# A change to a kernel

A Trainium2 kernel in Tile for eight cores. Each change is traced through the code before it is run; then its result is given, and at the end why.

## The inputs

From the reference program:

~~~python
kernel_name = 'mk_hybrid_d1_jaxref_r4_f88e99'
~~~

The reference program's inputs, by name, type and shape, before any split over the cores:

~~~text
L0_attn_a_x: bfloat16 [8, 1024, 256]
L0_attn_a_ln_w: bfloat16 [256]
L0_attn_a_ln_b: bfloat16 [256]
L0_attn_a_Wq: bfloat16 [256, 256]
L0_attn_a_Wk: bfloat16 [256, 256]
L0_attn_a_Wv: bfloat16 [256, 512]
L0_attn_a_Wg: bfloat16 [256, 512]
L0_attn_a_g_norm_w: bfloat16 [128]
L0_attn_a_Wo: bfloat16 [512, 256]
L0_attn_b_wq: bfloat16 [256, 256]
L0_attn_b_bq: bfloat16 [256]
L0_attn_b_wk: bfloat16 [256, 256]
L0_attn_b_bk: bfloat16 [256]
L0_attn_b_wv: bfloat16 [256, 256]
L0_attn_b_bv: bfloat16 [256]
L0_attn_b_wo: bfloat16 [256, 256]
L0_attn_b_bo: bfloat16 [256]
L0_attn_b_rel_bias: bfloat16 [32, 16]
L0_ffn_W_r: bfloat16 [256, 256]
L0_ffn_W_k: bfloat16 [256, 256]
L0_ffn_W_v: bfloat16 [256, 256]
L0_ffn_mu_r: bfloat16 [256]
L0_ffn_mu_k: bfloat16 [256]
~~~

## The kernel

This version passes the check below.

~~~python
import contextlib
import ml_dtypes
import numpy as np
import concourse.bass as bass
from concourse import mybir
from concourse.libnrt import PhysicalAddress
from concourse.replica_groups import (
    get_dma_mask_from_physical,
    logical_to_physical_core_id,
)
BF = mybir.dt.bfloat16
F32 = mybir.dt.float32
ACT = mybir.ActivationFunctionType
ALU = mybir.AluOpType
EPS = 1e-5
L_MIN, L_MAX = 1e-30, 1e30
T, D, NB = 1024, 256, 8
bf16 = ml_dtypes.bfloat16
def input_shard_spec():
    return {"L0_attn_a_x": (("core_a", "core_b", "hbm"), None, None)}
def _tables():
    p = np.arange(128)
    t = np.arange(T)
    d = p % 64
    inv = 1.0 / 10000.0 ** (np.arange(0, 64, 2, dtype=np.float64) / 64)
    ang = t[None, :] * inv[d % 32][:, None]
    sign = np.where(d < 32, -1.0, 1.0)[:, None]
    cos, sin = np.cos(ang), np.sin(ang) * sign
    cs = np.zeros((128, NB, 2, 4, 128))
    for s in range(4):
        pair = s % 2
        h = 2 * pair + p // 64
        g = np.log(1.0 - 2.0 ** (-5.0 - h))[:, None] * (t[None, :] + 1)
        w = np.exp(g) * 64**-0.5 if s < 2 else np.exp(-g)
        cs[:, :, 0, s, :] = (cos * w).reshape(128, NB, 128)
        cs[:, :, 1, s, :] = (sin * w).reshape(128, NB, 128)
    ident = np.eye(128)
    flip = np.eye(128)[::-1]
    causal = (p[None, :] >= p[:, None]).astype(np.float64)
    same = (p[:, None] // 32 == p[None, :] // 32) * (p[:, None] % 32 < 16).astype(np.float64)
    pick = same * (p[:, None] % 32 < 16) * (p[None, :] % 32 == 16)
    ones = np.ones((128, 1))
    n = np.arange(384) - 127
    bucket = np.where(
        n < 16,
        np.maximum(n, 0),
        np.minimum(
            31,
            16
            + (
                np.log(np.maximum(n, 1).astype(np.float32) / np.float32(16))
                / np.float32(np.log(128 / 16))
                * np.float32(16)
            ).astype(np.int32),
        ),
    )
    oneh = np.zeros((128, 384 + 128))
    oneh[bucket, np.arange(384)] += 1.0
    oneh[31, :384] -= 1.0
    oneh[0, 384:] += 1.0
    oneh[31, 384:] -= 1.0
    const = np.concatenate([ident, causal, flip, same, pick, oneh, ones, np.ones((128, 4))], axis=1)
    return cs.astype(bf16), const.astype(bf16)
def kernel(tc, ins, outs):
    nc = tc.nc
    v, g, a, pe, sp = nc.vector, nc.gpsimd, nc.scalar, nc.tensor, nc.sync
    out = outs[0]
    cs_np, const_np = _tables()
    cs_d = nc.inline_tensor(cs_np.reshape(128, -1), name="rope_tab")
    const_d = nc.inline_tensor(const_np, name="const_tab")
    NC_ = const_np.shape[1]
    kc_d = nc.dram_tensor("standin_scratch", [4, 128], BF)
    toep_d = nc.dram_tensor("toep_scratch", [16, 384], BF)
    blog_d = nc.dram_tensor("log_bias_scratch", [16, 384], F32)
    groups = [list(range(8))]
    with (
        tc.sbuf_pool(name="const", bufs=1) as cp,
        tc.sbuf_pool(name="state", bufs=1) as st,
        tc.sbuf_pool(name="ovl", bufs=1) as ov,
        tc.sbuf_pool(name="work", bufs=3) as wk,
        tc.sbuf_pool(name="probs", bufs=5) as pr,
        tc.psum_pool(name="pacc", bufs=1) as pacc,
    ):
        banks = contextlib.ExitStack()
        P = {
            "s": banks.enter_context(tc.psum_pool(name="psa", bufs=3)),
            "r": banks.enter_context(tc.psum_pool(name="pre", bufs=2)),
            "f": banks.enter_context(tc.psum_pool(name="pff", bufs=1)),
            "q": banks.enter_context(tc.psum_pool(name="pqq", bufs=1)),
        }
        x_all = st.tile([128, NB, D], BF, name="x_all")
        x_in = ins["L0_attn_a_x"][0].rearrange("(n p) d -> p n d", p=128)
        const = cp.tile([128, NC_], BF, name="const")
        cs = ov.tile([128, NB, 2, 4, 128], BF, name="cs", offset=16384)
        cs_src = cs_d[:].rearrange("p (n c s t) -> p n c s t", n=NB, c=2, s=4)
        def wload(name, kt, n, off=None):
            if off is None:
                t_ = cp.tile([128, kt, n], BF, name=name)
            else:
                t_ = ov.tile([128, kt, n], BF, name=name, offset=off)
            sp.dma_start(t_[:], ins[name].rearrange("(k p) n -> p k n", p=128))
            return t_
        vrow = ov.tile([16, 128], BF, name="vrow", offset=7168)
        brow = cp.tile([128, 4, 32], BF, name="brow")
        g.memset(brow[:], 0.0)
        relb = cp.tile([128, 16], BF, name="relb")
        g.memset(relb[:], 0.0)
        sp.dma_start(x_all[:, 0:2], x_in[:, 0:2])
        sp.dma_start(const[:, 0:256], const_d[:, 0:256])
        wq = wload("L0_attn_a_Wq", 2, 256)
        wk_ = wload("L0_attn_a_Wk", 2, 256)
        vecs = [("L0_attn_a_ln_w", 2), ("L0_attn_a_ln_b", 2), ("L0_ffn_mu_r", 2), ("L0_ffn_mu_k", 2), ("L0_attn_a_g_norm_w", 1)]
        row = 0
        for nm, k in vecs:
            sp.dma_start(vrow[row:row + k, :], ins[nm].rearrange("(k p) -> k p", p=128))
            row += k
        sp.dma_start(cs[:, 0], cs_src[:, 0])
        wv = wload("L0_attn_a_Wv", 2, 512)
        wg = wload("L0_attn_a_Wg", 2, 512)
        sp.dma_start(cs[:, 1], cs_src[:, 1])
        raw = {}
        def rload(i, nm):
            raw[nm] = wload(nm, 2, 256, off=1024 * i)
        sp.dma_start(const[:, 256:NC_], const_d[:, 256:NC_])
        sp.dma_start(relb[0:32, :], ins["L0_attn_b_rel_bias"][:, :])
        rload(0, "L0_ffn_W_r")
        rload(1, "L0_ffn_W_k")
        rload(2, "L0_ffn_W_v")
        wo_r = wload("L0_attn_a_Wo", 4, 256)
        rload(3, "L0_attn_b_wk")
        rload(4, "L0_attn_b_wq")
        for i, nm in enumerate(["L0_attn_b_bq", "L0_attn_b_bk"]):
            sp.dma_start(brow[4 * i:4 * i + 4, :, 0:16], ins[nm].rearrange("(g r i) -> g r i", g=4, r=4))
        sp.dma_start(brow[4:8, :, 16], const_d[4:8, 1153:1157])
        sp.dma_start(x_all[:, 2:8], x_in[:, 2:8])
        sp.dma_start(cs[:, 2:4], cs_src[:, 2:4])
        rload(5, "L0_attn_b_wv")
        bvb = cp.tile([128, 256], BF, name="bvb")
        bob = cp.tile([128, 256], BF, name="bob")
        sp.dma_start(bvb[:], ins["L0_attn_b_bv"][:].partition_broadcast(128))
        sp.dma_start(bob[:], ins["L0_attn_b_bo"][:].partition_broadcast(128))
        rload(6, "L0_attn_b_wo")
        sp.dma_start(cs[:, 4:8], cs_src[:, 4:8])
        ident = const[:, 0:128]
        causal = const[:, 128:256]
        flip = const[:, 256:384]
        same = const[:, 384:512]
        pick = const[:, 512:640]
        oneh = const[:, 640:1024]
        oneh0 = const[:, 1024:1152]
        onec = const[:, 1152:1153]
        wqr = cp.tile([128, 2, 256], BF, name="wqr")
        wkr = cp.tile([128, 2, 256], BF, name="wkr")
        for src, dst, cp_ in ((wq, wqr, a.copy), (wk_, wkr, g.tensor_copy)):
            sv = src[:].rearrange("p k (h e) -> p (k h) e", e=64)
            dv = dst[:].rearrange("p k (h e) -> p (k h) e", e=64)
            cp_(dv[:, :, 0:32], sv[:, :, 32:64])
            cp_(dv[:, :, 32:64], sv[:, :, 0:32])
        psw = pacc.tile([128, 16], BF, name="ps_vecs", tag="acc")
        pe.transpose(psw[:, 0:9], vrow[0:9, :], ident[0:9, 0:9])
        vf = cp.tile([128, 16], F32, name="vf")
        v.tensor_copy(vf[:, 0:9], psw[:, 0:9])
        lnwf, lnbf, gnwf = vf[:, 0:2], vf[:, 2:4], vf[:, 8:9]
        muf = vf[:, 4:8]
        nmuf = vf[:, 9:13]
        wo_s = wo_r
        bqk = cp.tile([128, 8], BF, name="bqk")
        def setup_scales():
            v.tensor_scalar(nmuf, muf, -1.0, 1.0, ALU.mult, ALU.add)
            v.tensor_scalar(wo_s[:], wo_r[:], gnwf, 0.5, ALU.mult, ALU.mult)
        def setup_bqk():
            ps = pacc.tile([128, 8], BF, name="ps_bqk", tag="acc")
            pe.transpose(ps[:], brow[0:8].rearrange("g r i -> g (r i)"), ident[0:8, 0:8])
            v.tensor_copy(bqk[:], ps[:])
        def wtrans(nm, key):
            ps = pacc.tile([128, 4, 128], BF, name="ps_tr", tag="acc")
            r_ = raw[nm]
            for kt in range(2):
                for dt_ in range(2):
                    pe.transpose(ps[:, kt * 2 + dt_, :], r_[:, dt_, kt * 128:kt * 128 + 128], ident)
            return ps
        def wplain(nm, scale=None):
            ps = wtrans(nm, nm)
            t_ = cp.tile([128, 2, 256], BF, name="T" + nm)
            src = ps[:].rearrange("p (k d) e -> p k (d e)", k=2)
            if scale is None:
                a.copy(t_[:], src)
            else:
                v.tensor_scalar(t_[:], src, scale, None, ALU.mult)
            return t_
        def wslot(nm):
            ps = wtrans(nm, nm)
            t_ = cp.tile([128, 2, 16, 32], BF, name="S" + nm)
            v.memset(t_[:].rearrange("p k h e -> p (k h e)").bitcast(F32), 0.0)
            a.copy(t_[:, :, :, 0:16], ps[:].rearrange("p (k d) (h e) -> p k (d h) e", k=2, e=16))
            return t_
        def setup_standin():
            sqw = wk.tile([128, 2, 512], BF, name="sqw", bufs=1)
            wf = W["bk"][:].rearrange("p k h e -> p k (h e)")
            a.activation(sqw[:], wf, ACT.Square)
            ps = pacc.tile([128, 4], F32, name="ps_kn", tag="acc")
            for gi in range(4):
                for kt in range(2):
                    pe.matmul(ps[:, gi:gi + 1], lhsT=sqw[:, kt, gi * 128:gi * 128 + 128], rhs=onec, start=(kt == 0), stop=(kt == 1))
            bsq = wk.tile([128, 4], F32, name="bsq", bufs=1)
            v.tensor_tensor(bsq[:], bqk[:, 4:8], bqk[:, 4:8], ALU.mult)
            nsq = wk.tile([128, 4], BF, name="nsq", bufs=1)
            v.tensor_tensor(nsq[:], ps[:], bsq[:], ALU.add)
            ps2 = pacc.tile([128, 4], F32, name="ps_kn2", tag="acc")
            pe.matmul(ps2[:], lhsT=same, rhs=nsq[:], start=True, stop=True)
            yield
            ks = wk.tile([128, 4], F32, name="ks", bufs=1)
            v.tensor_copy(ks[:], ps2[:])
            kr_ = wk.tile([128, 4], F32, name="krms", bufs=1)
            g.tensor_tensor(kr_[:], ks[:], phalf[:], ALU.pow)
            kb_ = wk.tile([128, 4], BF, name="krmsb", bufs=1)
            v.tensor_scalar(kb_[:], kr_[:], -2.3 / 3.19, None, ALU.mult)
            v.tensor_tensor(Wc[:], pick.unsqueeze(1).to_broadcast([128, 4, 128]), kb_[:].unsqueeze(2).to_broadcast([128, 4, 128]), ALU.mult)
            kcol = wk.tile([128, 4], BF, name="kcol", bufs=1)
            v.tensor_scalar(kcol[:], kr_[:], 1.15 / 3.19, None, ALU.mult)
            yield
            pst = pacc.tile([4, 128], BF, name="ps_kc", tag="acc")
            pe.transpose(pst[:], kcol[:], ident)
            krow = wk.tile([4, 128], BF, name="krow", bufs=1)
            v.tensor_copy(krow[:], pst[:])
            sp.dma_start(kc_d[:], krow[:])
            kbc = wk.tile([128, 16], BF, name="kbc", bufs=1)
            kcv = kc_d[:].rearrange("g (r i) -> (g r) i", i=32)[:, 0]
            sp.dma_start(kbc[:], kcv.partition_broadcast(128))
            wsum = wk.tile([128, 2, 16], F32, name="wsum", bufs=1)
            v.tensor_reduce(wsum[:], W["bq"][:, :, :, 0:16], axis=mybir.AxisListType.X, op=ALU.add)
            v.tensor_tensor(W["bq"][:, :, :, 16], wsum[:], kbc[:].unsqueeze(1).to_broadcast([128, 2, 16]), ALU.mult)
        def wshift(nm, m):
            ps = wtrans(nm, nm)
            ta = cp.tile([128, 2, 256], BF, name="A" + nm)
            tb_ = cp.tile([128, 2, 256], BF, name="B" + nm)
            src = ps[:].rearrange("p (k d) e -> p k (d e)", k=2)
            for kt in range(2):
                v.tensor_scalar(ta[:, kt], src[:, kt], muf[:, m * 2 + kt:m * 2 + kt + 1], None, ALU.mult)
                v.tensor_scalar(tb_[:, kt], src[:, kt], nmuf[:, m * 2 + kt:m * 2 + kt + 1], None, ALU.mult)
            return ta, tb_
        nhalf = cp.tile([128, 4], F32, name="nhalf")
        v.memset(nhalf[:], -0.5)
        phalf = cp.tile([128, 4], F32, name="phalf")
        v.memset(phalf[:], 0.5)
        Wc = cp.tile([128, 4, 128], BF, name="Wc")
        ET = cp.tile([128, 16, 2, 128], BF, name="ET")
        e0 = cp.tile([128, 16], BF, name="e0")
        blog0 = cp.tile([128, 16], F32, name="blog0")
        def setup_bias():
            psv = pacc.tile([16, 384], F32, name="ps_vec", tag="acc")
            pe.matmul(psv[:], lhsT=relb[:], rhs=oneh, start=True, stop=True)
            vec = wk.tile([16, 384], BF, name="vec", bufs=1)
            a.activation(vec[:], psv[:], ACT.Exp)
            sp.dma_start(toep_d[:], vec[:])
            vlog = wk.tile([16, 384], F32, name="vlog", bufs=1)
            a.copy(vlog[:], psv[:])
            sp.dma_start(blog_d[:], vlog[:])
            rev = ov.tile([128, 16, 256], BF, name="rev", offset=8192)
            td = toep_d[:]
            sp.dma_start(rev[:], bass.AP(tensor=td.tensor, offset=0, ap=[[1, 128], [384, 16], [1, 256]]))
            ps0 = pacc.tile([128, 16], F32, name="ps_e0", tag="acc")
            pe.matmul(ps0[:], lhsT=oneh0, rhs=relb[:], start=True, stop=True)
            a.activation(e0[:], ps0[:], ACT.Exp)
            v.tensor_copy(blog0[:], ps0[:])
            return rev
        def flip_bias_():
            rev = W["rev"]
            for i in range(8):
                psf = pacc.tile([128, 2, 2, 128], F32, name="ps_flip", tag="acc")
                pe.matmul(psf[:].rearrange("p a b c -> p (a b c)"), lhsT=flip, rhs=rev[:, 2 * i:2 * i + 2, :].rearrange("p a b -> p (a b)"), start=True, stop=True)
                for j in range(2):
                    a.copy(ET[:, 2 * i:2 * i + 2, j, :], psf[:, :, 1 - j, :])
                yield
        xlT = [st.tile([128, 2, 1 + T], BF, name=f"xlT{i}") for i in range(2)]
        for t_ in xlT:
            g.memset(t_[:, :, 0:1], 0.0)
        KT = st.tile([128, 4, T], BF, name="KT")
        Qc = st.tile([128, 4, T], BF, name="Qc")
        Qr = [st.tile([128, 16, 128], BF, name=f"Qr{i}") for i in range(2)]
        for i, t_ in enumerate(Qr):
            (v if i % 2 else g).memset(t_[:].rearrange("p h t -> p (h t)").bitcast(F32), 0.0)
        accS = st.tile([128, NB, 272], F32, name="accS")
        Vp = st.tile([128, NB, 16, 17], BF, name="Vp")
        Vf = st.tile([128, NB, 16, 17], BF, name="Vf")
        S32 = st.tile([128, 2, 128], F32, name="S32")
        Sb = [st.tile([128, 2, 128], BF, name=f"Sb{i}") for i in range(4)]
        qm = [st.tile([128, 2, 2, 128], BF, name=f"qm{i}") for i in range(4)]
        for t_ in qm:
            g.memset(t_[:], 0.0)
        g.memset(Vp[:, :, :, 16:17], 1.0)
        yout = st.tile([128, NB, D], BF, name="yout")
        def ln_stats(src):
            st6 = wk.tile([128, 6], F32, name="st6")
            mv = wk.tile([128, 2], F32, name="mv")
            v.bn_stats(st6[:], src)
            v.bn_aggr(mv[:], st6[:])
            return mv
        def norm_T(src, k, pool):
            st6 = wk.tile([128, 2, 6], F32, name="st6p")
            mv = wk.tile([128, 2, 2], F32, name="mvp")
            for i in range(k):
                v.bn_stats(st6[:, i], src[:, i])
            for i in range(k):
                v.bn_aggr(mv[:, i], st6[:, i])
            ve = wk.tile([128, 2], F32, name="vep")
            r_ = wk.tile([128, 2], F32, name="rrp")
            v.tensor_scalar(ve[:, 0:k], mv[:, 0:k, 1], EPS, None, ALU.add)
            g.tensor_tensor(r_[:, 0:k], ve[:, 0:k], nhalf[:, 0:k], ALU.pow)
            xn = wk.tile([128, 2, 256], BF, name="xn", bufs=2)
            ps = P[pool].tile([128, 2, 2, 128], BF, name="ps_nT", tag="ps")
            for i in range(k):
                v.tensor_scalar(xn[:, i], src[:, i], mv[:, i, 0:1], r_[:, i:i + 1], ALU.subtract, ALU.mult)
                for kt in range(2):
                    pe.transpose(ps[:, kt, i, :], xn[:, i, kt * 128:kt * 128 + 128], ident)
            return ps
        x2b = st.tile([128, NB, D], F32, name="x2b")
        shift = st.tile([128, NB], F32, name="shift")
        def retention(n, x1):
            xt = x_all[:, n, :]
            early = n < 4
            rp, tg_ = (P["s"], "s") if n < 2 else (P["r"], "ps")
            mv = ln_stats(xt)
            ve = wk.tile([128, 2], F32, name="ve2")
            rr = wk.tile([128, 2], F32, name="rr2")
            v.tensor_scalar(ve[:, 0:1], mv[:, 1:2], EPS, None, ALU.add)
            v.tensor_scalar(ve[:, 1:2], mv[:, 1:2], 1.0 + EPS, EPS * EPS, ALU.mult, ALU.add)
            g.tensor_tensor(rr[:], ve[:], nhalf[:, 0:2], ALU.pow)
            nn = wk.tile([128, 256], BF, name="nn")
            v.tensor_scalar(nn[:], xt, mv[:, 0:1], rr[:, 1:2], ALU.subtract, ALU.mult)
            psn = rp.tile([128, 2, 128], BF, name="ps_nn", tag=tg_)
            for kt in range(2):
                pe.transpose(psn[:, kt, :], nn[:, kt * 128:kt * 128 + 128], ident)
            r1 = wk.tile([128, 1], F32, name="r1")
            v.tensor_scalar(r1[:], rr[:, 0:1], 1.0, None, ALU.add)
            v.tensor_tensor(shift[:, n:n + 1], mv[:, 0:1], rr[:, 0:1], ALU.mult)
            nT = wk.tile([128, 2, 128], BF, name="nT", bufs=4)
            for kt in range(2):
                a.activation(nT[:, kt, :], psn[:, kt, :], ACT.Identity, bias=lnbf[:, kt:kt + 1], scale=lnwf[:, kt:kt + 1])
            yield
            psq = rp.tile([128, 4, 128], F32, name="ps_q", tag=tg_)[:]
            psr = rp.tile([128, 4, 128], F32, name="ps_r", tag=tg_)[:]
            for ps, w0, w1 in ((psq, wq, wk_), (psr, wqr, wkr)):
                for s in range(4):
                    w = w0 if s < 2 else w1
                    for kt in range(2):
                        pe.matmul(ps[:, s, :], lhsT=w[:, kt, (s % 2) * 128:(s % 2) * 128 + 128], rhs=nT[:, kt, :], start=(kt == 0), stop=(kt == 1))
            rcs = wk.tile([128, 2, 4, 128], BF, name="rcs", bufs=2)
            rc, rs = rcs[:, 0], rcs[:, 1]
            if early:
                a.copy(rc, psq)
                a.copy(rs, psr)
                v.tensor_tensor(rcs[:], rcs[:], cs[:, n], ALU.mult)
            else:
                v.tensor_tensor(rc[:], psq, cs[:, n, 0], ALU.mult)
                v.tensor_tensor(rs[:], psr, cs[:, n, 1], ALU.mult)
            kT = wk.tile([128, 2, 128], BF, name="kT", bufs=4)
            v.tensor_tensor(kT[:], rc[:, 2:4], rs[:, 2:4], ALU.add)
            qmt = qm[n % 4]
            v.tensor_tensor(qmt[0:64, :, 0, :], rc[0:64, 0:2], rs[0:64, 0:2], ALU.add)
            v.tensor_tensor(qmt[64:128, :, 1, :], rc[64:128, 0:2], rs[64:128, 0:2], ALU.add)
            yield
            psv = rp.tile([128, 512], F32, name="ps_v", tag=tg_)[:]
            psg = rp.tile([128, 512], F32, name="ps_g", tag=tg_)[:]
            for kt in range(2):
                pe.matmul(psv, lhsT=nT[:, kt, :], rhs=wv[:, kt, :], start=(kt == 0), stop=(kt == 1))
            vb = wk.tile([128, 512], BF, name="vb", bufs=4)
            a.copy(vb[:], psv)
            for kt in range(2):
                pe.matmul(psg, lhsT=nT[:, kt, :], rhs=wg[:, kt, :], start=(kt == 0), stop=(kt == 1))
            tg = wk.tile([128, 512], BF, name="tg", bufs=4)
            a.activation(tg[:], psg, ACT.Tanh, scale=0.5)
            sg = tg
            v.scalar_tensor_tensor(sg[:], tg[:], 1.0, psg, ALU.add, ALU.mult)
            yield
            if n < NB - 1:
                psk = rp.tile([128, 2, 128], BF, name="ps_k", tag=tg_)
                for pair in range(2):
                    pe.transpose(psk[:, pair, :], kT[:, pair, :], ident)
                kt_ = wk.tile([128, 2, 128], BF, name="ktok")
                v.tensor_copy(kt_[:], psk[:])
                psm = rp.tile([128, 2, 128], F32, name="ps_m", tag=tg_)
                for h_ in range(4):
                    o_ = 64 * (h_ % 2)
                    pe.matmul(psm[o_:o_ + 64, h_ // 2, :], lhsT=kt_[:, h_ // 2, o_:o_ + 64], rhs=vb[:, h_ * 128:h_ * 128 + 128], start=True, stop=True)
                if n == 0:
                    v.tensor_copy(S32[:], psm[:])
                else:
                    v.tensor_tensor(S32[:], psm[:], S32[:], ALU.add)
                a.copy(Sb[(n + 1) % 4][:], S32[:])
            yield
            psa = rp.tile([128, 4, 128], F32, name="ps_a", tag=tg_)
            for pair in range(2):
                pe.matmul(psa[:, 2 * pair:2 * pair + 2, :].rearrange("p a b -> p (a b)"), lhsT=kT[:, pair, :], rhs=qmt[:, pair].rearrange("p a b -> p (a b)"), start=True, stop=True)
            am = wk.tile([128, 4, 128], BF, name="am")
            v.tensor_tensor(am[:], psa[:], causal.unsqueeze(1).to_broadcast([128, 4, 128]), ALU.mult)
            pso = rp.tile([128, 4, 128], F32, name="ps_o", tag=tg_)
            for h_ in range(4):
                pe.matmul(pso[:, h_, :], lhsT=am[:, h_, :], rhs=vb[:, h_ * 128:h_ * 128 + 128], start=True, stop=(n == 0))
                if n > 0:
                    pe.matmul(pso[:, h_, :], lhsT=qmt[:, h_ // 2, h_ % 2, :], rhs=Sb[n % 4][:, h_ // 2, :], start=False, stop=True)
            yield
            ss = wk.tile([128, 4], F32, name="ss")
            sq = wk.tile([128, 512], BF, name="sq", bufs=1)
            for h_ in range(4):
                a.activation(sq[:, h_ * 128:h_ * 128 + 128], pso[:, h_, :], ACT.Square, scale=128.0**-0.5, accum_out=ss[:, h_:h_ + 1])
            sse = wk.tile([128, 4], F32, name="sse")
            ro = wk.tile([128, 4], F32, name="ro")
            v.tensor_scalar(sse[:], ss[:], EPS, None, ALU.add)
            g.tensor_tensor(ro[:], sse[:], nhalf[:], ALU.pow)
            og = wk.tile([128, 4, 128], BF, name="og")
            v.tensor_tensor(og[:].rearrange("p a b -> p (a b)"), pso[:].rearrange("p a b -> p (a b)"), sg[:], ALU.mult)
            ogn = og
            g.tensor_tensor(ogn[:], og[:], ro[:].unsqueeze(2).to_broadcast([128, 4, 128]), ALU.mult)
            yield
            pst = rp.tile([128, 4, 128], BF, name="ps_ot", tag=tg_)
            for h_ in range(4):
                pe.transpose(pst[:, h_, :], ogn[:, h_, :], ident)
            oT = wk.tile([128, 4, 128], BF, name="oT")
            (a.copy if early else v.tensor_copy)(oT[:], pst[:])
            yield
            psy = rp.tile([128, 256], F32, name="ps_y", tag=tg_)
            for h_ in range(4):
                pe.matmul(psy[:], lhsT=oT[:, h_, :], rhs=wo_s[:, h_, :], start=(h_ == 0), stop=(h_ == 3))
            v.scalar_tensor_tensor(x1, xt, r1[:, 0:1], psy[:], ALU.mult, ALU.add)
            yield
        def ffn(n, k, xin, which, dst):
            ps = norm_T(xin, k, "f")
            xT = xlT[which]
            lo = n * 128
            v.tensor_copy(xT[:, :, 1 + lo:1 + lo + k * 128].rearrange("p a (b t) -> p a b t", t=128), ps[:, :, 0:k])
            yield
            psr = P["f"].tile([128, 2, 256], F32, name="ps_r", tag="ps")
            for i in range(k):
                for j, (w, o_) in enumerate(((W["ra"], 1), (W["rb"], 0))):
                    for kt in range(2):
                        b0 = lo + o_ + i * 128
                        pe.matmul(psr[:, i], lhsT=xT[:, kt, b0:b0 + 128], rhs=w[:, kt, :], start=(j == 0 and kt == 0), stop=(j == 1 and kt == 1))
            tr = wk.tile([128, 2, 256], BF, name="tr", bufs=2)
            a.activation(tr[:, 0:k], psr[:, 0:k], ACT.Tanh, scale=0.5)
            yield
            psk = P["f"].tile([128, 2, 256], F32, name="ps_fk", tag="ps")
            kr = wk.tile([128, 2, 256], BF, name="kr", bufs=2)
            kw = k * 128
            for dt_ in range(2):
                for j, (w, o_) in enumerate(((W["ka"], 1), (W["kb"], 0))):
                    for kt in range(2):
                        pe.matmul(psk[:, dt_, 0:kw], lhsT=w[:, kt, dt_ * 128:dt_ * 128 + 128], rhs=xT[:, kt, lo + o_:lo + o_ + kw], start=(j == 0 and kt == 0), stop=(j == 1 and kt == 1))
            a.activation(kr[:, :, 0:kw], psk[:, :, 0:kw], ACT.Relu)
            v.tensor_tensor(kr[:, :, 0:kw], kr[:, :, 0:kw], kr[:, :, 0:kw], ALU.mult)
            yield
            psv = P["f"].tile([128, 2, 256], F32, name="ps_fv", tag="ps")
            for i in range(k):
                for dt_ in range(2):
                    pe.matmul(psv[:, i], lhsT=kr[:, dt_, i * 128:i * 128 + 128], rhs=W["vt"][:, dt_, :], start=(dt_ == 0), stop=(dt_ == 1))
            y = wk.tile([128, 2, 256], F32, name="y", bufs=1)
            for i in range(k):
                v.scalar_tensor_tensor(y[:, i], tr[:, i], 1.0, psv[:, i], ALU.add, ALU.mult)
                (g if k == 2 else v).tensor_tensor(dst[:, i], y[:, i], xin[:, i], ALU.add)
            yield
        def qkv(n, x2):
            ps = norm_T(x2[:], 2, "q")
            xT = wk.tile([128, 2, 256], BF, name="xbT", bufs=2)
            v.tensor_copy(xT[:], ps[:].rearrange("p a b t -> p a (b t)"))
            yield
            tok = slice(n * 128, n * 128 + 256)
            copy = a.copy if n < 4 else v.tensor_copy
            def bias(ps_, i, s, last):
                pe.matmul(ps_[:, s, :], lhsT=brow[:].rearrange("g r i -> g (r i)"), rhs=ident[:, i:i + 1].to_broadcast([128, 256]), start=False, stop=last, skip_group_check=True)
            def proj(ps_, w, half):
                for s in range(2):
                    sl = 2 * half + s
                    for kt in range(2):
                        pe.matmul(ps_[:, s, :], lhsT=w[:, kt, sl * 4:sl * 4 + 4, :].rearrange("p h e -> p (h e)"), rhs=xT[:, kt, :], start=(s == 0 and kt == 0), stop=False, skip_group_check=True)
            for half in range(2):
                h2 = slice(2 * half, 2 * half + 2)
                psk = P["q"].tile([128, 2, 256], F32, name="ps_bk", tag="ps")
                proj(psk, W["bk"], half)
                for s in range(2):
                    bias(psk, 4 + 2 * half + s, s, s == 1)
                copy(KT[:, h2, tok], psk[:])
                yield
                psq = P["q"].tile([128, 2, 256], F32, name="ps_bq", tag="ps")
                proj(psq, W["bq"], half)
                qa = wk.tile([128, 2, 256], BF, name="qa", bufs=2)
                a.activation(qa[:], psq[:], ACT.Relu)
                for s in range(2):
                    pe.matmul(psq[:, s, :], lhsT=Wc[:, 2 * half + s, :], rhs=qa[:, s, :], start=False, stop=False, skip_group_check=True)
                    bias(psq, 2 * half + s, s, s == 1)
                copy(Qc[:, h2, tok], psq[:])
                yield
            psv = P["q"].tile([128, 2, 256], F32, name="ps_bv", tag="ps")
            for i in range(2):
                for kt in range(2):
                    pe.matmul(psv[:, i], lhsT=xT[:, kt, i * 128:i * 128 + 128], rhs=W["bv"][:, kt, :], start=(kt == 0), stop=(kt == 1))
            for i in range(2):
                v.tensor_tensor(Vp[:, n + i, :, 0:16], psv[:, i].rearrange("p (h e) -> p h e", e=16), bvb[:].rearrange("p (h e) -> p h e", e=16), ALU.add)
                g.tensor_tensor(Vf[:, n + i], Vp[:, n + i], e0[:].unsqueeze(2).to_broadcast([128, 16, 17]), ALU.mult)
            yield
        nq = [0]
        def load_q(n):
            t_ = Qr[nq[0] % len(Qr)]
            nq[0] += 1
            tv = t_[:].rearrange("p (g r) t -> p g r t", r=4)
            for r in range(4):
                rs_ = slice(32 * r, 32 * r + 32)
                sp.dma_start(tv[rs_, :, r, :], Qc[rs_, :, n * 128:n * 128 + 128])
            return t_
        def wave(J):
            return [(q, [J] if q < 2 * J else list(range(J + 1))) for q in range(2 * J + 2)]
        def group(J, n, kps, hw):
            qt = load_q(n)
            todo = [(kp, hg) for kp in kps for hg in range(16 // hw)]
            acc = pacc.tile([128, 512], F32, name="acc")
            held = []
            def pv(kp, hg, p, first, last):
                for i in range(hw):
                    h_ = hw * hg + i
                    for k in range(2):
                        kb = 2 * kp + k
                        vv = Vf if kb > n else Vp
                        pe.matmul(acc[:, h_ * 17:h_ * 17 + 17], lhsT=p[:, i, k, :], rhs=vv[:, kb, h_, :], start=(first and i == 0 and k == 0), stop=(last and i == hw - 1 and k == 1), skip_group_check=True)
            for idx, (kp, hg) in enumerate(todo):
                s = P["s"].tile([128, hw, 2, 128], F32, name="s")
                for i in range(hw):
                    h_ = hw * hg + i
                    for k in range(2):
                        kb = 2 * kp + k
                        pe.matmul(s[:, i, k, :], lhsT=KT[:, h_ // 4, kb * 128:kb * 128 + 128], rhs=qt[:, h_, :], start=True, stop=True, skip_group_check=True)
                p = pr.tile([128, hw, 2, 128], BF, name="p")
                a.activation(p[:].rearrange("p a b c -> p (a b c)"), s[:].rearrange("p a b c -> p (a b c)"), ACT.Exp, scale=0.25)
                hs = slice(hw * hg, hw * hg + hw)
                if kp == n // 2 and n % 2 == 1:
                    v.tensor_tensor(p[:], p[:], ET[:, hs], ALU.mult)
                elif kp == n // 2:
                    v.tensor_tensor(p[:, :, 0, :], p[:, :, 0, :], ET[:, hs, 1, :], ALU.mult)
                elif n % 2 == 0 and kp == n // 2 - 1:
                    v.tensor_tensor(p[:, :, 1, :], p[:, :, 1, :], ET[:, hs, 0, :], ALU.mult)
                held.append((kp, hg, p, idx == 0))
                if len(held) > 2:
                    pv(*held.pop(0), False)
                yield
            while held:
                pv(*held.pop(0), not held)
            if n // 2 == J:
                v.tensor_copy(accS[:, n], acc[:, 0:272])
            else:
                v.tensor_tensor(accS[:, n], acc[:, 0:272], accS[:, n], ALU.add)
        def attn_out(n, x3):
            av = accS[:, n].rearrange("p (h e) -> p h e", e=17)
            rl = wk.tile([128, 16], F32, name="rl")
            v.reciprocal(rl[:], av[:, :, 16])
            an = wk.tile([128, 16, 16], BF, name="an")
            v.tensor_tensor(an[:], av[:, :, 0:16], rl[:].unsqueeze(2).to_broadcast([128, 16, 16]), ALU.mult)
            ps = P["f"].tile([128, 2, 128], BF, name="ps_aT", tag="ps")
            anf = an[:].rearrange("p h e -> p (h e)")
            for kt in range(2):
                pe.transpose(ps[:, kt, :], anf[:, kt * 128:kt * 128 + 128], ident)
            yield
            aT = wk.tile([128, 2, 128], BF, name="aT")
            v.tensor_copy(aT[:], ps[:])
            psy = P["f"].tile([128, 256], F32, name="ps_ay", tag="ps")
            for kt in range(2):
                pe.matmul(psy[:], lhsT=aT[:, kt, :], rhs=W["bo"][:, kt, :], start=(kt == 0), stop=(kt == 1))
            v.scalar_tensor_tensor(x3, psy[:], shift[:, n:n + 1], x2b[:, n, :], ALU.subtract, ALU.add)
            yield
        W = {}
        def prepare():
            setup_scales()
            W["rev"] = setup_bias()
            yield
            W["ra"], W["rb"] = wshift("L0_ffn_W_r", 0)
            yield
            W["ka"], W["kb"] = wshift("L0_ffn_W_k", 1)
            yield
            W["vt"] = wplain("L0_ffn_W_v", 0.5)
            yield
        def prepare2():
            W["bq"] = wslot("L0_attn_b_wq")
            yield
            W["bk"] = wslot("L0_attn_b_wk")
            setup_bqk()
            yield
            yield from setup_standin()
            W["bv"] = wplain("L0_attn_b_wv")
            yield
            W["bo"] = wplain("L0_attn_b_wo")
            yield
        x1s = {}
        def pair_tile(J, what):
            if (J, what) not in x1s:
                x1s[J, what] = wk.tile([128, 2, 256], F32, name=what, bufs=2, tag="x1" if what == "x3" else what)
            return x1s[J, what]
        def layer1(n):
            yield from retention(n, pair_tile(n // 2, "x1")[:, n % 2])
        def layer2(J):
            n = 2 * J
            x2 = pair_tile(J, "x2")[:]
            yield from ffn(n, 2, pair_tile(J, "x1")[:], 0, x2)
            g.tensor_tensor(x2b[:, n:n + 2, :], x2, bob[:].unsqueeze(1).to_broadcast([128, 2, 256]), ALU.add)
            yield
        def lockstep(x_, y_, lag):
            for _ in range(lag):
                next(x_, None)
                yield
            live = [x_, y_]
            while live:
                for f in list(live):
                    if next(f, live) is live:
                        live.remove(f)
                    yield
        def first(J):
            return lockstep(layer1(2 * J), layer1(2 * J + 1), 2)
        def attention(J):
            for q, kps in wave(J):
                yield from group(J, q, kps, 2)
        def tail(n):
            x3 = pair_tile(n // 2, "x3")
            yield from attn_out(n, x3[:, n % 2])
            if n >= 6:
                yield from ffn(n, 1, x3[:, n % 2:n % 2 + 1], 1, yout[:, n:n + 1, :])
            elif n % 2:
                yield from ffn(n - 1, 2, x3[:], 1, yout[:, n - 1:n + 1, :])
        def together(main, back, per):
            due = 0.0
            for _ in main:
                due += per
                while due >= 1.0:
                    due -= 1.0
                    next(back, None)
            for _ in back:
                pass
        def emit(streams, ahead):
            end, at = {}, [0.0] * len(streams)
            while any(streams):
                best = None
                for i, st_ in enumerate(streams):
                    if st_ and all(d in end for d in st_[0][1]):
                        t_ = max([at[i]] + [end[d] for d in st_[0][1]])
                        if best is None or t_ - ahead[i] < best[0]:
                            best = (t_ - ahead[i], i, t_)
                _, i, t_ = best
                name, _, gen, cost = streams[i][0]
                if next(gen, streams) is streams:
                    end[name] = t_
                    at[i] = t_
                    streams[i].pop(0)
                else:
                    at[i] = t_ + cost
        def delayed(gen, steps):
            for _ in range(steps):
                yield
            yield from gen
        pairs = range(4)
        emit([
            [("R%d" % J, [], first(J), 1.0) for J in (0, 2)],
            [("R1", [], delayed(first(1), 9), 1.0), ("R3", [], first(3), 1.0)],
            [("p1", [], prepare(), 3.0), ("p2", [], prepare2(), 0.5), ("x", ["R0"], flip_bias_(), 1.0)],
            [("F%d" % J, ["R%d" % J, "p1"], layer2(J), 1.7) for J in pairs],
            [("Q%d" % J, ["F%d" % J, "p2"], qkv(2 * J, pair_tile(J, "x2")), 2.2) for J in pairs],
            [("A%d" % J, ["Q%d" % J, "x"], attention(J), 0.5) for J in range(3)],
        ], [0.0, 0.0, 0.0, 4.0, 4.0, -4.0])
        banks.close()
        P["s"] = banks.enter_context(tc.psum_pool(name="psc", bufs=3))
        P["f"] = banks.enter_context(tc.psum_pool(name="ptl", bufs=1))
        recv = ov.tile([128, 8, NB, D], BF, name="recv", offset=0)
        PIECES = [(0, 2), (2, 4), (4, 6), (6, 7), (7, 8)]
        out_v = out.rearrange("b (n p) d -> p b n d", p=128)
        both = [mybir.EngineType.Pool, mybir.EngineType.SP]
        def send(cc, i):
            n0, n1 = PIECES[i]
            sp.dma_start(out_v[:, 0, n0:n1], yout[:, n0:n1, :])
            for arm in tc.SwitchCoreId(both, n=128):
                rank = arm.logical % 8
                if rank == 0:
                    cc.wait_entry_barrier(synchronizes=[recv[:]])
                else:
                    dst_phys = logical_to_physical_core_id(arm.logical - rank, arm.node_id_4)
                    pa = PhysicalAddress.from_phys(dst_phys)
                    cc.remote_dma(recv[:, rank, n0:n1, :], yout[:, n0:n1, :], remote_sem=cc.sems[i], pid=pa.pnc, routing_id=pa.rid, dma_engine_mask=get_dma_mask_from_physical(arm.pa.phys, dst_phys))
        def collect(cc, i):
            n0, n1 = PIECES[i]
            for arm in tc.SwitchCoreId(both, n=128):
                if arm.logical % 8 == 0:
                    total = 0
                    for r in range(1, 8):
                        src_phys = logical_to_physical_core_id(arm.logical + r, arm.node_id_4)
                        total += bin(get_dma_mask_from_physical(src_phys, arm.pa.phys)).count("1")
                    cc.wait_inc(cc.sems[i], total, acquire=[recv[:, :, n0:n1, :]])
                    for n in range(n0, n1):
                        sp.dma_start(out_v[:, 1:8, n], recv[:, 1:8, n, :])
        fine_here = st.tile([128, 16], BF, name="fine_here")
        fine_all = st.tile([128, 8, 16], BF, name="fine_all")
        verdict = st.tile([128, 1], mybir.dt.int32, name="verdict")
        def judge():
            lv = accS[:].rearrange("p n (h e) -> p n h e", e=17)[:, :, :, 16]
            ok = wk.tile([128, NB, 16], F32, name="ok", bufs=1)
            v.tensor_scalar(ok[:], lv, L_MIN, None, ALU.is_ge)
            v.scalar_tensor_tensor(ok[:], lv, L_MAX, ok[:], ALU.is_le, ALU.mult)
            okr = wk.tile([128, 1], BF, name="okr", bufs=1)
            v.tensor_reduce(okr[:], ok[:], axis=mybir.AxisListType.XY, op=ALU.min)
            ps = P["f"].tile([128, 1], F32, name="ps_ok", tag="ps")
            pe.matmul(ps[:], lhsT=onec.to_broadcast([128, 128]), rhs=okr[:], start=True, stop=True)
            v.tensor_copy(fine_here[:], ps[:].to_broadcast([128, 16]))
        with tc.collective(replica_groups=groups, shared_outs=[recv[:], fine_all[:]], sems=len(PIECES) + 1) as cc:
            def ending(n):
                yield from tail(n)
                done = [i for i, (n0, n1) in enumerate(PIECES) if n1 == n + 1]
                for i in done:
                    send(cc, i)
                    if i:
                        collect(cc, i - 1)
            back = iter(())
            for q, kps in wave(3):
                together(group(3, q, kps, 4), back, 2.0 if len(kps) == 1 else 0.6)
                back = ending(q)
            judge()
            told = cc.remote_dma_broadcast_einops(fine_all[:], fine_here[:], remote_sem=cc.sems[len(PIECES)], repeat="R p f -> S p R f")
            for _ in back:
                pass
            collect(cc, len(PIECES) - 1)
            cc.wait_inc(cc.sems[len(PIECES)], told, acquire=[fine_all[:]])
        low = wk.tile([128, 1], F32, name="low", bufs=1)
        v.tensor_reduce(low[:], fine_all[:], axis=mybir.AxisListType.XY, op=ALU.min)
        v.tensor_scalar(verdict[:], low[:], 127.5, None, ALU.is_ge)
        fine = nc.values_load(verdict[0:1, 0:1], min_val=0, max_val=1)
        banks.close()
        def exact(n, sp_, tp_, ap_):
            qt = load_q(n)
            bt = blog_d[:]
            for h_ in range(16):
                ps = sp_.tile([128, T], F32, name="ps_x")
                for i in range(2):
                    pe.matmul(ps[:, 512 * i:512 * i + 512], lhsT=qt[:, h_, :], rhs=KT[:, h_ // 4, 512 * i:512 * i + 512], start=True, stop=True)
                log_b = pr.tile([128, 2, 128], F32, name="log_b", tag="p")
                for j in range(2):
                    sp.dma_start(log_b[:, j, :], bass.AP(tensor=bt.tensor, offset=384 * h_ + 127 + 128 * (1 - j), ap=[[1, 128], [-1, 128]]))
                sc, ms = [], ex.tile([128, 3], F32, name="ms")
                for i in range(2):
                    c_ = pr.tile([128, 4, 128], F32, name="sc", tag="p")
                    sc.append(c_)
                    for b in range(4):
                        kb = 4 * i + b
                        src = ps[:, 128 * kb:128 * kb + 128]
                        if kb in (n - 1, n):
                            v.scalar_tensor_tensor(c_[:, b, :], src, 0.25, log_b[:, kb - n + 1, :], ALU.mult, ALU.add)
                        elif kb < n:
                            v.tensor_scalar(c_[:, b, :], src, 0.25, None, ALU.mult)
                        else:
                            v.tensor_scalar(c_[:, b, :], src, 0.25, blog0[:, h_:h_ + 1], ALU.mult, ALU.add)
                    v.tensor_reduce(ms[:, i:i + 1], c_[:], axis=mybir.AxisListType.XY, op=ALU.max)
                v.tensor_tensor(ms[:, 2:3], ms[:, 0:1], ms[:, 1:2], ALU.max)
                v.tensor_scalar(ms[:, 2:3], ms[:, 2:3], -1.0, None, ALU.mult)
                p = pr.tile([128, NB, 128], BF, name="px", tag="p")
                for i in range(2):
                    a.activation(p[:, 4 * i:4 * i + 4, :], sc[i][:], ACT.Exp, bias=ms[:, 2:3])
                pt = tp_.tile([128, NB, 128], BF, name="ps_xt")
                for kb in range(NB):
                    pe.transpose(pt[:, kb, :], p[:, kb, :], ident)
                pT = pr.tile([128, NB, 128], BF, name="pT", tag="p")
                v.tensor_copy(pT[:], pt[:])
                acc = ap_.tile([128, 17], F32, name="ps_xa")
                for kb in range(NB):
                    pe.matmul(acc[:], lhsT=pT[:, kb, :], rhs=Vp[:, kb, h_, :], start=(kb == 0), stop=(kb == NB - 1))
                v.tensor_copy(accS[:, n, h_ * 17:h_ * 17 + 17], acc[:])
        for J in range(NB // 2):
            x1s.pop((J, "x3"))
        with tc.If(fine < 1):
            with (
                tc.sbuf_pool(name="exact", bufs=1) as ex,
                tc.psum_pool(name="px", bufs=1) as sp_,
                tc.psum_pool(name="pxt", bufs=1) as tp_,
                tc.psum_pool(name="pxa", bufs=1) as ap_,
                tc.psum_pool(name="pxf", bufs=1) as pf_,
            ):
                P["f"] = pf_
                with tc.collective(replica_groups=groups, shared_outs=[recv[:]], sems=len(PIECES)) as cc:
                    for n in range(NB):
                        exact(n, sp_, tp_, ap_)
                        for _ in tail(n):
                            pass
                    for i in range(len(PIECES)):
                        send(cc, i)
                        collect(cc, i)
~~~

## The check

Each version is built for the chip and then run in the instruction-level simulator with its race detector on. The run must end, and the outputs must be finite and agree with the reference within bounds. A version can fail by a data race, a semaphore race, a deadlock, NaN or inf, wrong values, a read of memory that it has not written, or a refusal by the build. The simulator fills memory that was never written with NaN and refuses most reads of bytes that still belong to an earlier tile. Tile gives a tile its slot at its first write; tiles of one tag take their slots in the order in which the code first writes them, while other ready work may be reordered; a deadlock over slots is found when the kernel is built. The race detector takes semaphore waits and drains, with what follows from them, as order. Queue order serves between TensorE's matmuls and transposes, except in the row-tile case below; on another engine it does not order a compute instruction's write after an earlier compute instruction's read, whatever the distance. It also counts as data races, when nothing orders them, two engines on one PSUM bank and 32-partition quadrant, reads included; two matmuls from different row tiles of one tiling mode into one bank and quadrant; and two Pool instructions in which different Q7 cores both read or both write the same 16 partitions, the cores being counted from each operand's start partition. A wait on an engine's compute instruction covers its earlier compute instructions. Most reads of SBUF or PSUM bytes last written under another tensor's name are refused, padding included.

## Change 1, to the kernel above

~~~diff
--- before.py
+++ after.py
@@ -316,6 +316,7 @@
             return ps
         x2b = st.tile([128, NB, D], F32, name="x2b")
         shift = st.tile([128, NB], F32, name="shift")
+        stated, scored = set(), set()
         def retention(n, x1):
             xt = x_all[:, n, :]
             early = n < 4
@@ -373,6 +374,9 @@
             sg = tg
             v.scalar_tensor_tensor(sg[:], tg[:], 1.0, psg, ALU.add, ALU.mult)
             yield
+            while (n and n - 1 not in stated) or (n > 3 and n - 3 not in scored):
+                yield
+            stated.add(n)
             if n < NB - 1:
                 psk = rp.tile([128, 2, 128], BF, name="ps_k", tag=tg_)
                 for pair in range(2):
@@ -389,6 +393,9 @@
                     v.tensor_tensor(S32[:], psm[:], S32[:], ALU.add)
                 a.copy(Sb[(n + 1) % 4][:], S32[:])
             yield
+            while n and n - 1 not in stated:
+                yield
+            scored.add(n)
             psa = rp.tile([128, 4, 128], F32, name="ps_a", tag=tg_)
             for pair in range(2):
                 pe.matmul(psa[:, 2 * pair:2 * pair + 2, :].rearrange("p a b -> p (a b)"), lhsT=kT[:, pair, :], rhs=qmt[:, pair].rearrange("p a b -> p (a b)"), start=True, stop=True)
@@ -654,12 +661,12 @@
         pairs = range(4)
         emit([
             [("R%d" % J, [], first(J), 1.0) for J in (0, 2)],
-            [("R1", [], delayed(first(1), 9), 1.0), ("R3", [], first(3), 1.0)],
+            [("R1", [], delayed(first(1), 16), 1.0), ("R3", [], first(3), 1.0)],
             [("p1", [], prepare(), 3.0), ("p2", [], prepare2(), 0.5), ("x", ["R0"], flip_bias_(), 1.0)],
             [("F%d" % J, ["R%d" % J, "p1"], layer2(J), 1.7) for J in pairs],
             [("Q%d" % J, ["F%d" % J, "p2"], qkv(2 * J, pair_tile(J, "x2")), 2.2) for J in pairs],
             [("A%d" % J, ["Q%d" % J, "x"], attention(J), 0.5) for J in range(3)],
-        ], [0.0, 0.0, 0.0, 4.0, 4.0, -4.0])
+        ], [0.0, -4.0, 0.0, 12.0, 12.0, 0.0])
         banks.close()
         P["s"] = banks.enter_context(tc.psum_pool(name="psc", bufs=3))
         P["f"] = banks.enter_context(tc.psum_pool(name="ptl", bufs=1))
~~~

### Trace

1. Hunks in order.
 - Hunk 1 adds two Python sets, `stated` and `scored`. They use no memory.
 - Hunk 2 adds a build-time gate before the state step. That step touches `psk`/`psm` (pool "pre", tag "ps", 2 slots), `S32` and `Sb[(n+1)%4]`.
 - Hunk 3 adds a gate before the score step (`psa`, `pso`, read of `Sb[n%4]`).
 - Hunk 4 changes the R1 delay from 9 to 16, and the `ahead` list to 0, -4, 0, 12, 12, 0. Only code order moves.

2. Can the gates spin for ever in Python? Each wait yields, and `emit` then adds the cost to `at[i]`, so another stream is chosen. n=1 needs 0. In `lockstep`, n=0's 4th step precedes n=1's 4th, so nothing waits in R0. R0 has 2+7+9 = 18 yields and ends at 18. R2 (n=4,5) then starts at 18. R1's first real step has time 16, key 20. n=4 needs `stated` 3 from the other stream, which itself needs only 2 and 1. The build ends.

3. Code order by key (stream 0 first on ties). n4 steps 1, 2, 3 fall at 18, 19, 20, and n2 steps 1-3 at 20, 21, 22. n5's first three are at 21, 23, 25, and n3's at 23, 25, 27. n4 waits from 22 and n5 from 27. State steps come at n2: 24, n3: 29, n4: 30, n5: 31. R1 ends at time 34, key 38, so n6 starts at 38 and meets its state at 42 with 5 stated and 3 scored.

4. Does any `Sb` buffer hold the wrong state? State n writes `Sb[(n+1)%4]`, whose previous reader is `pso(n-3)`. `n - 3 not in scored` puts that read earlier in the code. `pso(n)` reads what state n-1 wrote, and `stated` orders that. The sets are filled before the instructions, but no yield lies between the add and them. n=3 writes `Sb[0]`, which n=0 never reads (`if n > 0`). `S32` accumulates in order 0..6. `qm[n%4]` for 2, 3, 4, 5 are four different buffers, and `qm[0]` is rewritten at 19, after n=0's reads.

5. Four retentions are now open: do 4-slot tags suffice? `kT` order is 0, 1, 4, 2, 5, 3, likewise `vb` and `tg`. Those of 0 and 1 have their last readers before 18, so 4, 2, 5, 3 fill exactly four slots. `vb(6)` comes at 40, after `pso(2)` at 26. That fits.

6. `r1` has only 3 slots and lives to the last step. Could it deadlock? Order is 0, 1, 4, 2, 5, 3, so `r1(3)` finds 4, 2 and 5 live. A slot opens when `v.scalar_tensor_tensor(x1, xt, r1[:, 0:1], ...)` of n=2 runs. By data that needs `Sb[2]` from n=1, nothing of n=3; by tag order its `psy` follows `psa` and `pso` of n=3, which do not need `r1(3)`. `nn(3)`, `kT(3)` and state 3 read `rr`, not `r1`, so they proceed meanwhile, and n=4 gets its `Sb[0]`. Slots come from a free pool, so `r1(3)` takes the one n=2 frees at key 32, before its own use at 36. No cycle.

7. PSUM tag "ps" of "pre", 2 slots. Only `pso` crosses a yield, and its readers (Square, `og`) need `sg` and no later "ps" tile. Every other tile is drained in its own step. Progress holds with one slot.

8. `x1` tag, 2 slots: `x1(1)` is first written at 32, `x1(2)` at 38, `x1(3)` at 50. F0 (deps R0 at 18, p1 at 15) is emitted directly at 18, freeing `x1(0)`. F1 is emitted once R1 ends at 38, before `x1(3)`.

9. `x2` tag, 2 slots: Q0 runs at keys 14.5 to 27.7, before F2's `x2(2)` at about 42. Q1 runs at 30.5 to 43.7, so it frees `x2(1)` before F3's `x2(3)` at 56.

10. `pacc` tag "acc", one slot. p1, p2 and then `flip_bias_` end by about 26. A0 depends on Q0 (39.7) and "x", so no set-up tile is interleaved in an open `acc` group. Tag "s" of "psa" is used by R0 until 18, then by attention alone.

11. Reads before writes: F, Q and A still carry their dependency names, so `W[...]`, `KT`, `Vp` and `ET` are written earlier in code. F stays in pair order on `xlT[0]`. `recv` over `cs` still follows all of `emit`. No operand, shape or size changed, and Tile derives the semaphores from the new order.

12. Weighing. No fault found. The riskiest place is `r1` with four retentions open, closed by n=2's final `scalar_tensor_tensor` needing nothing that reads `r1(3)`. Next is `Sb` reuse, closed by the `scored` gate. The forecast is a pass, with slot deadlock as the residual risk.

Verdict before the run: it passes the check (chance of passing: 85 in 100).

### Result

The version passed the check.

## Why change 1 passed

A near version read memory that it had not written, or went out of bounds:

~~~text
concourse.bass_interp.WorkerFailure: Worker process crashed during simulation: 1 (exit code 1), 2 (exit code 1), 3 (exit code 1), 4 (exit code 1), 5 (exit code 1), 6 (exit code 1), 7 (exit code 1), 8 (exit code 1)
Worker 1 raised RuntimeError: Attempt to read data for sbuf tensor Sb0_210 (id: 46) accessed memory that's uninitialized
(The other workers' errors are in this exception's `raised`, and on stderr.)
~~~

From that version to this one:

~~~diff
--- before.py
+++ after.py
@@ -317,4 +317,5 @@
         x2b = st.tile([128, NB, D], F32, name="x2b")
         shift = st.tile([128, NB], F32, name="shift")
+        stated, scored = set(), set()
         def retention(n, x1):
             xt = x_all[:, n, :]
@@ -374,4 +375,7 @@
             v.scalar_tensor_tensor(sg[:], tg[:], 1.0, psg, ALU.add, ALU.mult)
             yield
+            while (n and n - 1 not in stated) or (n > 3 and n - 3 not in scored):
+                yield
+            stated.add(n)
             if n < NB - 1:
                 psk = rp.tile([128, 2, 128], BF, name="ps_k", tag=tg_)
@@ -390,4 +394,7 @@
                 a.copy(Sb[(n + 1) % 4][:], S32[:])
             yield
+            while n and n - 1 not in stated:
+                yield
+            scored.add(n)
             psa = rp.tile([128, 4, 128], F32, name="ps_a", tag=tg_)
             for pair in range(2):
~~~

The risk is code order. Tile orders a reader behind the write that precedes it in the code, so a state must be written earlier in the code than it is read. `delayed(first(1), 16)` with `-4.0` starts n=2 at key 20, while R2 starts n=4 at 18.

Ungated, n=4 would reach its score step at key 24, before n=3's state step at 29. That score step reads `Sb[n % 4]`, which is `Sb[0]`. Its only writer in the whole kernel is n=3, through `a.copy(Sb[(n + 1) % 4][:], S32[:])`. The near version lacks exactly the gates, and its message names `Sb0_210` as uninitialized, which fits this read.

Here `n - 1 not in stated` holds n=4 from 22 until n=3 has stated at 29. State 4 is then written at 30 and state 5 at 31. `S32` therefore also accumulates in order; in the near version n=4 would add its state at 22, before n=2 at 24.

`n - 3 not in scored` keeps state n from overwriting `Sb[(n+1)%4]` before `pso` of n-3 is in the code. No yield lies between either `add` and the instructions it stands for.

The check's text fails a read of unwritten memory, and the message reports one; that a read finds only what earlier code wrote follows from Tile tracking dependencies in code order. The simulator pass settles nothing about the chip.

The trace in hindsight. Steps 3 and 4 decided it: recounted, the state keys 24, 29, 30 and 31 hold, and the `stated` gate closes the `Sb[0]` read that broke the near version.

Step 1 puts `psk`/`psm` in pool "pre"; for n=0 and n=1 they come from "psa", tag "s", as step 10 says.

Step 8, "p1 at 15": `prepare` has four yields at cost 3.0, so p1 ends at 12; 15 is the end of p2. F0 still starts at 18.

Step 6, "`nn(3)`, `kT(3)` and state 3 read `rr`": only `nn` reads `rr`; `kT` reads `rc` and `rs`, and the state reads `kt_` and `vb`. None reads `r1`, so the conclusion stands.

Step 6's reliance on a free slot pool and on reordering, and step 7's progress with few PSUM slots, rested on builder behaviour. The pass settles that no slot deadlock arose.

To carry over. When a change reorders interleaved generators that share rotating state buffers, list the code order of each buffer's write and read, and check that a build-time gate puts each state's write before its read and each read before the buffer's next write.
